# Pre-norm gated scan layer followed by a top-2 mixture of experts

A Trainium2 kernel in raw Bass, and a series of changes to it. Each change is traced through the code, then its result is given.

The kernel normalises the rows, runs a gated scan layer, normalises again into `z_all`, and stores those rows to `z_dram`. It then works through numbered slots: shared-expert slots, six lone slots of 128 rows, and 32 routed slots of 256 rows, with the halves of `x_rows` chosen by slot parity and those of `x_stage` and `y_rows` by the parity of the block number. DVE builds the row lists `idx_x` and `idx_y` with the help of one-hot matmuls, Pool gathers and scatters rows by them, and SP moves weights and sorted rows. PE multiplies, using high and low weight parts in the shared and routed slots, while ACT and DVE round, turn and combine operands. Counting semaphores such as `xT_psum`, `x_put`, `x_ld`, `down_free` and `wlo_ready` order the engines, because many buffers share the same SBUF bytes.

## The inputs

The reference program's inputs, by name, type and shape:

~~~text
L0_attn_x: float32 [4, 1024, 256]
L0_attn_w_qkva: float32 [768, 256]
L0_attn_gamma: float32 [256]
L0_ffn_router_w: float32 [7, 256]
L0_ffn_w_gate: float32 [7, 256, 1024]
L0_ffn_w_up: float32 [7, 256, 1024]
L0_ffn_w_down: float32 [7, 1024, 256]
L0_ffn_sw_gate: float32 [1, 256, 1024]
L0_ffn_sw_up: float32 [1, 256, 1024]
L0_ffn_sw_down: float32 [1, 1024, 256]
~~~

## The kernel

This version passes the check below. Parts that the changes do not touch are left out, as marked.

~~~python
from contextlib import ExitStack
import concourse.bass as bass
from concourse import mybir
F32 = mybir.dt.float32
F32R = mybir.dt.float32r
I32 = mybir.dt.int32
ALU = mybir.AluOpType
ACT = mybir.ActivationFunctionType
AX_X = mybir.AxisListType.X
P = 128
SLOT = 256
EPS = 1e-5
TINY2 = 1e-24
LOWEST = -3.0e38
def preln_scan_moe_kernel(nc, x, w_qkva, gamma, router_w, w_gate, w_up, w_down,
                          sw_gate, sw_up, sw_down, out):
    B, S, D = x.shape
    E, _, H = w_gate.shape
    N = B * S
    TILES = N // P
    CH = 512
    CT = CH // P
    NC = N // CH
    KD = D // P
    JH = H // P
    EP = 8
    TOP = 2
    ST = SLOT // P
    SHARED = N // SLOT
    SBN = 6
    SA = SHARED - SBN
    BLOCKS = (TOP * N + E * (P - 1)) // P
    NS = E - 1
    ROUTED = (BLOCKS - NS + 1) // 2
    FULL = ROUTED * SLOT
    THR = N // P
    COLS = NS + ROUTED * ST
    FIRST_LONE = 9
    LATE = 12
    R0 = SA + NS
    LONES = [n for n in range(FIRST_LONE, R0) if n != LATE]
    assert len(LONES) == NS and R0 % 2 == 0
    assert NS % 2 == 0 and ROUTED % 2 == 0 and COLS >= BLOCKS and (BLOCKS - E) // 2 < ROUTED
    GT = 8
    CHUNKS = TOP * TILES // GT
    PAIRS = JH // 2
    WPART = KD * H
    assert B == 4 and S == 2 * CH and KD == 2 and WPART == JH * D and SBN % 2 == 0 and E < EP
    x_t = x.rearrange("b (k p) d -> p (b k) d", p=P)
    out_t = out.rearrange("b (k p) d -> p (b k) d", p=P)
    z_dram = nc.dram_tensor("z_rows", [N, D], F32).ap()
    sorted_dram = nc.dram_tensor("sorted_rows", [COLS * P, D], F32).ap()
    y_dram = nc.dram_tensor("expert_rows", [TOP * N + COLS * P, D], F32).ap()
    BK = 32
    NBK = P // BK
    LD = 16 * NBK
    def piece_of(dram, n, size, a):
        v = dram.rearrange("(s b j) (a c) -> s a j b c", b=size // BK, j=BK, a=NBK)
        return v[bass.ds(n, 1), a].rearrange("s j b c -> (s j) b c")
    def rows_of(dram, slot):
        return dram.rearrange("(s t p) d -> s p t d", p=P, t=ST)[bass.ds(slot, 1)].rearrange(
            "a p t d -> p (a t) d")
    with ExitStack() as ctx:
        base = [(nc.sbuf_base + 31) // 32 * 32]
        def place(name, shape, dtype=F32, at=None):
            free = 4
            for n in shape[1:]:
# ... lines 68 to 71 left out
            return nc.alloc_sbuf_tensor_at(name, shape, dtype, offset=at), at
        def sb(name, shape, dtype=F32, at=None):
            return place(name, shape, dtype, at)[0]
        resid = sb("resid", [P, TILES, D])
        raw = sb("raw", [P, 3, WPART])
        w_both, w_hi, w_lo, w_at = [], [], [], []
        for b in range(2):
            t, at = place(f"w_both{b}", [P, 2, 3, WPART], F32R)
            w_both.append(t)
            w_hi.append(t[:, 0])
            w_lo.append(t[:, 1])
            w_at.append(at)
        h_hi, h_at = place("h_hi", [P, JH, SLOT], F32R)
        h_lo = sb("h_lo", [P, JH, SLOT], F32R)
# ... lines 86 to 92 left out
        h32_early = sb("h32_early", [P, 2, 2, SLOT], at=y_at)
        z_all = sb("z_all", [P, TILES, D], at=w_at[1])
        hT_at = w_at[1] + 4 * TILES * D
        hT_hi = sb("hT_hi", [P, 2, KD, CH], F32R, at=hT_at)
        hT_lo = sb("hT_lo", [P, 2, KD, CH], F32R, at=hT_at + 8 * KD * CH)
# ... lines 98 to 108 left out
        incl = sb("incl", [P, EP, TILES], at=hT_at + 8 * KD * CH)
        cmp = sb("cmp", [P, EP, THR], at=hT_at + 8 * KD * CH + 1024)
        owner_c = sb("owner_c", [1, ROUTED, E], at=hT_at + 8 * KD * CH + 2048)
        spill_c = sb("spill_c", [1, NS, E], at=hT_at + 8 * KD * CH + 2048 + 4 * ROUTED * EP)
        spill = sb("spill", [1, 3, EP], at=hT_at + 8 * KD * CH + 2048 + 4 * (ROUTED + NS) * EP)
        halves, odd, o_incl, o_base, lone_at, lone_to = (
            sb(n, [P, EP], at=hT_at + 12 * KD * CH + 4 * EP * i)
            for i, n in enumerate(("halves", "odd", "o_incl", "o_base", "lone_at", "lone_to")))
        spill_to = sb("spill_to", [P, 1], at=hT_at + 12 * KD * CH + 24 * EP)
        w_spare = [sb("w_spare0", [P, 3, WPART], at=w_at[1]), sb("w_spare1", [P, 3, WPART], at=w_at[1] + 12 * WPART)]
        w_lone = [raw, w_spare[0], w_spare[1], raw, w_spare[0], w_spare[1]]
        w_first = sb("w_first", [P, 3, WPART], at=w_at[0] + 12 * WPART)
        assert len(w_lone) == NS
        xs_lone = sb("xs_lone", [P, 2, KD, SLOT], at=xs_at)
        h_lone = sb("h_lone", [P, JH, SLOT], at=h_at)
        hot_lo = sb("hot_lo", [P, 2, GT, P], F32R, at=w_at[1])
        hot_val = sb("hot_val", [P, 2, GT, 2, P], F32R, at=w_at[1] + 8 * GT * P)
        hot_hi = sb("hot_hi", [P, GT, COLS], at=w_at[1] + 24 * GT * P)
        pos_lo = sb("pos_lo", [P, TOP, TILES], at=w_at[1] + 24 * GT * P + 4 * GT * COLS)
        pos_hi = sb("pos_hi", [P, TOP, TILES], at=w_at[1] + 24 * GT * P + 4 * GT * COLS + 4 * TOP * TILES)
        rows_f = sb("rows_f", [P, 2, COLS], at=w_at[1] + 24 * GT * P + 4 * GT * COLS + 8 * TOP * TILES)
        assert 24 * GT * P + 4 * GT * COLS + 8 * TOP * TILES + 8 * COLS <= 4 * TILES * D and COLS <= P
        got = sb("got", [P, 2, ST + 4, TOP, D], at=w_at[1])
        ident = sb("ident", [P, P])
        below = sb("below", [P, P])
        ones = sb("ones", [P, P])
        count_i = sb("count_i", [P, P + 1], I32, at=w_at[0])
        count_f = sb("count_f", [P, P])
        lane = sb("lane", [P, 1])
        eps = sb("eps", [P, CT])
        power = sb("power", [P, CT])
        r_nat = sb("r_nat", [E, D])
# ... lines 141 to 157 left out
        DESC, SLOTS = iota_f[:, 0:EP], iota_f[0:1, EP:EP + ROUTED]
        assert EP + ROUTED <= 48
        logits = sb("logits", [P, TILES, EP])
        first = sb("first", [P, TOP, TILES, EP])
        tmp = sb("tmp", [P, TILES, EP])
        count = sb("count", [P, EP, TILES])
        keep = sb("keep", [P, EP, TILES])
        top = sb("top", [P, TOP, TILES])
        col = sb("col", [P, TILES])
        gap = sb("gap", [P, TILES])
        mix_w = sb("mix_w", [P, TOP, TILES])
        n_slots = sb("n_slots", [P, EP])
        s_incl = sb("s_incl", [P, EP])
        s_base = sb("s_base", [P, EP])
        pos_f = sb("pos_f", [P, TILES])
        pos_i = sb("pos_i", [P, TILES], I32)
        idx_x = sb("idx_x", [P, COLS], I32)
        idx_y = sb("idx_y", [P, COLS], I32)
        owner_f = sb("owner_f", [1, NS + ROUTED])
        owner = sb("owner", [1, NS + ROUTED], I32)
        assert base[0] <= nc.sbuf_usable_end, base[0]
        ps = ctx.enter_context(nc.psum_tensor("ps", [P, 8, 512], F32))
        def sem(name):
            return ctx.enter_context(nc.semaphore(name))
# ... lines 182 to 205 left out
        hT_split = sem("hT_split")
        a_psum, kv_psum, q_psum = sem("a_psum"), sem("kv_psum"), sem("q_psum")
        a_ready = sem("a_ready")
        y_ready = sem("y_ready")
        o_ready = sem("o_ready")
        o_psum = sem("o_psum")
        res_ready = sem("res_ready")
        scaled2 = sem("scaled2")
        z_ready = sem("z_ready")
        z_out = [sem(f"z_out{g}") for g in range(NC)]
        z_ld = sem("z_ld")
        zT_psum = sem("zT_psum")
        zT_ready = sem("zT_ready")
        lg_psum = sem("lg_psum")
        lg_ready = sem("lg_ready")
        hot_clear = sem("hot_clear")
        hot_made = sem("hot_made")
        hot_used = sem("hot_used")
        listed = sem("listed")
        hot = sem("hot")
        pre_psum = sem("pre_psum")
        gap_ready = sem("gap_ready")
        mix_ready = sem("mix_ready")
        routed = sem("routed")
        y_free = sem("y_free")
        gath = [sem("gath0"), sem("gath1")]
        x_put = [sem("x_put0"), sem("x_put1")]
        x_ld = [sem("x_ld0"), sem("x_ld1")]
        xT_psum = sem("xT_psum")
        xhi_ready = sem("xhi_ready")
        x_split = sem("x_split")
# ... lines 237 to 251 left out
        PARTS = (2, 1, 0)
        PART_BANKS = (0, 1, 6)
        WARM = (14, 4)
        NB0 = R0 + ROUTED
        def slot_of(i):
            return LONES[i] if i < NS else R0 + i - NS
        def lones_before(n):
            return sum(k < n for k in LONES)
        def blocks_of(i):
            return 1 if i < NS else ST
        def col_of(i):
            return i if i < NS else NS + (i - NS) * ST
        def signals(i):
            return 16 * sum(blocks_of(k) for k in range(i % 2, i + 1, 2))
        LISTED = 3 + CHUNKS // 2
        assert LISTED == FIRST_LONE - 2
        OTHERS = 4
        GR = ST + OTHERS
        MIXES = TOP * GR
        T0 = SA * ST
        assert (SBN - 1) * OTHERS == T0
        def h32_of(par, early):
            return h32_early[:, par, :, :] if early else ps[:, 7, :].rearrange("p (j n) -> p j n", j=2)
        block = ctx.enter_context(nc.Block())
        def raw_rows(gate, up, down):
            return (gate.rearrange("(p k) h -> p k h", p=P), up.rearrange("(p k) h -> p k h", p=P),
                    down.rearrange("(j p) d -> p j d", p=P))
# ... lines 279 to 281 left out
        def parts_of(w):
            return [w[:, 0, :].rearrange("p (k h) -> p k h", k=KD),
                    w[:, 1, :].rearrange("p (k h) -> p k h", k=KD),
                    w[:, 2, :].rearrange("p (j d) -> p j d", j=JH)]
        @block.sync
        def _(sp):
# ... lines 288 to 297 left out
            def load_x(n, slot, dram, par):
                sp.wait_ge(xT_psum, n + 1)
                for a in range(NBK):
                    sp.dma_start(x_rows[a * BK:(a + 1) * BK, par, :, :], piece_of(dram, slot, SLOT, a)
                                 ).then_inc(x_ld[par], 16)
# ... lines 303 to 305 left out
            def store_z(g):
                sp.wait_ge(z_ready, g + 1)
                sp.dma_start(z_v[g], z_all[:, g * CT:(g + 1) * CT, :]).then_inc(z_out[g], 16)
            for g in range(NC - 1):
                store_z(g)
                sp.wait_ge(z_out[g], 16)
                if g >= 1:
                    sp.wait_ge(zT_ready, g)
# ... lines 314 to 321 left out
            def load_w(sources, m):
                for k in (1, 0, 2):
                    sp.wait_ge(wlo_ready[k], m)
                    sp.dma_start(raw_v[k], sources[k]).then_inc(raw_in[k], 16)
            def rows_of_expert(i):
                e = sp.value_load(owner[0:1, bass.ds(i, 1)], min_val=0, max_val=E - 1)
                def of(w):
                    return w[bass.ds(e, 1)].rearrange("a r c -> (a r) c")
                return raw_rows(of(w_gate), of(w_up), of(w_down))
            def load_expert(r, m):
                load_w(rows_of_expert(r + NS), m)
            def load_all(i, dst, signals):
                sources = rows_of_expert(i)
                for k in (1, 0, 2):
                    sp.dma_start(parts_of(dst)[k], sources[k]).then_inc(signals[k], 16)
            def put_x(i):
                sp.wait_ge(gath[i % 2], signals(i))
                if i < NS:
                    sp.dma_start(sorted_dram[i * P:(i + 1) * P], x_stage[:, i % 2, 0, :]).then_inc(x_put[i % 2], 16)
                else:
                    sp.dma_start(rows_of(sorted_dram, i - NS + NS // ST), x_stage[:, i % 2, :, :]
                                 ).then_inc(x_put[i % 2], 16)
            def load_sorted(i):
                n = slot_of(i)
                sp.wait_ge(xT_psum, n + 1)
                sp.wait_ge(x_put[i % 2], 16 * (i // 2 + 1))
                for a in range(NBK):
                    if i < NS:
                        sp.dma_start(x_rows[a * BK:(a + 1) * BK, n % 2, 0:P // BK, :], piece_of(sorted_dram, i, P, a)
                                     ).then_inc(x_ld[n % 2], 16)
                    else:
                        sp.dma_start(x_rows[a * BK:(a + 1) * BK, n % 2, :, :],
                                     piece_of(sorted_dram, i - NS + NS // ST, SLOT, a)).then_inc(x_ld[n % 2], 16)
            def load_lone(i):
                if i >= 3:
                    sp.wait_ge(down_psum, slot_of(i - 3) + 2)
                load_all(i, w_lone[i], (lone_in[i], lone_in[i], lone_down_in[i]))
            def put_pair(r, par, nth):
                sp.wait_ge(gath[par], nth)
                sp.dma_start(rows_of(sorted_dram, r + NS // ST), x_stage[:, par, :, :]).then_inc(x_put[par], 16)
            def load_pair(r, par, nth):
                sp.wait_ge(x_put[par], nth)
                for a in range(NBK):
                    sp.dma_start(x_rows[a * BK:(a + 1) * BK, par, :, :],
                                 piece_of(sorted_dram, r + NS // ST, SLOT, a)).then_inc(x_ld[par], 16)
            store_z(NC - 1)
            sp.wait_ge(z_out[NC - 1], 16)
            for u in range(2):
                load_x(2 + u, 2 + u, z_dram, u)
            for n in range(4, FIRST_LONE):
                load_x(n, n, z_dram, n % 2)
            sp.wait_ge(listed, 1)
            for i in range(2):
                put_x(i)
                load_sorted(i)
            for k in range(3):
                sp.wait_ge(wlo_ready[k], 1)
            sp.wait_ge(routed, 1)
            load_lone(0)
            for i in range(2, 4):
                put_x(i)
            load_lone(1)
            load_sorted(2)
            load_lone(2)
            load_x(LATE, SA - 1, z_dram, LATE % 2)
            load_lone(3)
            load_sorted(3)
            put_x(4)
            load_lone(4)
            put_x(5)
            load_sorted(4)
            load_lone(5)
            load_sorted(5)
            put_x(NS)
            sp.wait_ge(down_psum, LATE + 2)
            load_all(NS, w_first, first_in)
            load_sorted(NS)
            put_x(NS + 1)
            sp.wait_ge(down_psum, slot_of(3) + 2)
            load_expert(1, 1)
            sp.wait_ge(xT_psum, slot_of(NS + 1) + 1)
            P0 = 16 * (NS // 2)
            with sp.Fori(0, ROUTED // 2 - 1) as i:
                load_pair(i * 2 + 1, 1, i * 16 + (P0 + 16))
                put_pair(i * 2 + 2, 0, i * (16 * ST) + (P0 + 32 * ST))
                load_expert(i * 2 + 2, i * 2 + 3)
                load_pair(i * 2 + 2, 0, i * 16 + (P0 + 32))
                put_pair(i * 2 + 3, 1, i * (16 * ST) + (P0 + 32 * ST))
                load_expert(i * 2 + 3, i * 2 + 4)
            load_pair(ROUTED - 1, 1, P0 + 8 * ROUTED)
            load_w(raw_rows(sw_gate[0], sw_up[0], sw_down[0]), ROUTED + 1)
            for u in range(2):
                load_x(NB0 + u, SA + u, z_dram, u)
            def store(j, others=OTHERS):
                sp.wait_ge(mixed, j * MIXES + TOP * (ST + others))
                if others:
                    t0 = j * OTHERS
# ... lines 419 to 422 left out
                sp.dma_start(out_t[:, bass.ds(t0, ST), :], resid[:, bass.ds(t0, ST), :]).then_inc(outs, 16)
            y_of = y_dram[0:TOP * N].rearrange("(k t p) d -> p k t d", k=TOP, p=P)
            def load_got(j, u, others=OTHERS):
                for k in range(TOP):
                    sp.dma_start(got[:, u, 0:ST, k, :], y_of[:, k, bass.ds(j * ST + T0, ST), :]
                                 ).then_inc(got_in[u], 16)
# ... lines 429 to 443 left out
        def _(pool):
            made = [0]
            def own(ins):
                made[0] += 1
                ins.then_inc(pool_step, 1)
            def step(ins):
                own(ins)
                pool.wait_ge(pool_step, made[0])
# ... lines 452 to 467 left out
            pool.tensor_copy(count_f[:, :], count_i[:, 0:P]).then_inc(consts, 1)
            pool.tensor_copy(lane[:, :], count_i[:, P:P + 1]).then_inc(consts, 1)
            def inv_sqrt(out, a):
                step(pool.tensor_tensor(out, a, power[:, :], ALU.pow))
            def scales1(g):
# ... lines 473 to 478 left out
                step(pool.tensor_tensor(p_len[:, :], mv1[:, ts, 0], scale1[:, ts], ALU.mult))
                pool.tensor_scalar(bias1[:, ts], p_len[:, :], -1.0, None, ALU.mult
                                   ).then_inc(scaled1, 1)
                pool.wait_ge(scaled1, g + 1)
            def scales2(g):
                ts = slice(g * CT, (g + 1) * CT)
                pool.wait_ge(mv2_ready, g + 1)
                step(pool.tensor_tensor(p_var[:, :], mv2[:, ts, 1], eps[:, :], ALU.add))
                inv_sqrt(scale2[:, ts], p_var[:, :])
                step(pool.tensor_tensor(p_len[:, :], mv2[:, ts, 0], scale2[:, ts], ALU.mult))
                pool.tensor_scalar(bias2[:, ts], p_len[:, :], -1.0, None, ALU.mult
                                   ).then_inc(scaled2, 1)
                pool.wait_ge(scaled2, g + 1)
            def split_lo(k, m, buf, source=raw):
                pool.wait_ge(whi_ready[k], m + 1)
                pool.tensor_tensor(w_lo[buf][:, k, :], source[:, k, :], w_hi[buf][:, k, :].bitcast(F32),
                                   ALU.subtract).then_inc(wlo_ready[k], 1)
            pool.wait_ge(pool_step, made[0])
            for g in range(3):
                scales1(g)
            for g in range(NC):
                if g >= 1:
                    scales2(g - 1)
                if g + 3 < NC:
                    scales1(g + 3)
                if 4 <= g < 7:
                    split_lo(g - 4, 0, 0)
            scales2(NC - 1)
            for g in range(NC):
                pool.wait_ge(z_out[g], 16)
            pool.wait_ge(zT_psum, 1)
            pool.memset(hot_val[:, :, :, :, :].bitcast(F32), 0.0).then_inc(hot_clear, 1)
            def gather_x(i):
                if i >= NS + 2:
                    pool.wait_ge(xT_psum, slot_of(i) + 1)
                if i >= 2:
                    pool.wait_ge(x_put[i % 2], 16 * (i // 2))
                for t in range(blocks_of(i)):
                    c = col_of(i) + t
                    pool.indirect_dma_start(
                        x_stage[:, i % 2, t, :], None, z_dram,
                        bass.IndirectOffsetOnAxis(ap=idx_x[:, c:c + 1], axis=0),
                        bounds_check=N - 1).then_inc(gath[i % 2], 16)
            def scatter_y(i):
                if i >= 1:
                    pool.wait_ge(y_out[(i - 1) % 2], signals(i - 1))
                    pool.sem_inc(y_free, 1)
                pool.wait_ge(down_free, slot_of(i) + 2)
                for t in range(blocks_of(i)):
                    c = col_of(i) + t
                    pool.indirect_dma_start(
                        y_dram, bass.IndirectOffsetOnAxis(ap=idx_y[:, c:c + 1], axis=0),
                        y_rows[:, i % 2, t, :], None, bounds_check=TOP * N + COLS * P - 1).then_inc(y_out[i % 2], 16)
            pool.wait_ge(listed, 1)
            for i in range(4):
                gather_x(i)
            pool.wait_ge(listed, 2)
            for i in range(2):
                scatter_y(i)
                gather_x(i + 4)
            scatter_y(2)
            gather_x(NS)
            gather_x(NS + 1)
            scatter_y(3)
            split_lo(0, 1, 0, w_first)
            scatter_y(4)
            split_lo(2, 1, 0, w_first)
            scatter_y(5)
            split_lo(0, 2, 1)
            gather_x(NS + 2)
            for r in range(ROUTED):
                if r:
                    scatter_y(NS + r - 1)
                split_lo(2, r + 2, 1 - r % 2)
                if r + 3 < ROUTED:
                    gather_x(NS + r + 3)
                if r + 3 <= ROUTED + 1:
                    split_lo(0, r + 3, r % 2)
            scatter_y(NS + ROUTED - 1)
        @block.scalar
        def _(act):
            for k, (dst, src) in enumerate((
                    (g_nat[:, :], gamma.rearrange("(k p) -> k p", p=P)),
                    (r_nat[:, :], router_w))):
                act.dma_start(dst, src).then_inc(small_in, 16)
            def h_rows(g):
                act.wait_ge(scaled1, g + 1)
                for t in range(g * CT, (g + 1) * CT):
                    last = act.activation(z_all[:, t, :], resid[:, t, :], ACT.Identity,
                                          scale=scale1[:, t:t + 1], bias=bias1[:, t:t + 1])
                last.then_inc(h_ready1, 1)
# ... lines 570 to 581 left out
            def x_hi(n, par):
                act.wait_ge(xT_psum, n + 3)
                act.activation(xs_hi[:, par, :, :], ps[:, 6, :].rearrange("p (k n) -> p k n", k=KD),
                               ACT.Copy).then_inc(xhi_ready, 1)
            def z_rows(g):
                act.wait_ge(scaled2, g + 1)
                for t in range(g * CT, (g + 1) * CT):
                    last = act.activation(z_all[:, t, :], resid[:, t, :], ACT.Identity,
                                          scale=scale2[:, t:t + 1], bias=bias2[:, t:t + 1])
                last.then_inc(z_ready, 1)
# ... lines 592 to 598 left out
            def zT_copy():
                act.wait_ge(zT_psum, 1)
                act.wait_ge(zT_ready, NC - 1)
                act.activation(zT[NC - 1][:, :, :], ps[:, 0:2, :], ACT.Copy).then_inc(zT_ready, 1)
# ... lines 603 to 629 left out
            def round_half(k, buf, source, half):
                cols = slice(half * WPART // 2, (half + 1) * WPART // 2)
                ins = act.activation(w_hi[buf][:, k, cols], source[:, k, cols], ACT.Copy)
                if half:
                    ins.then_inc(whi_ready[k], 1)
            def round_w(k, buf, load, half):
                if half == 0:
                    act.wait_ge(raw_in[k], load)
                round_half(k, buf, raw, half)
            def round_first(k, half):
                act.wait_ge(first_in[k], 16)
                round_half(k, 0, w_first, half)
            def lone(i, between=()):
# ... lines 643 to 656 left out
                act.activation(y_rows[:, i % 2, 0, :], ps[:, 4, 0:D], ACT.Copy).then_inc(down_free, 1)
            def slot(n, u, r=None, down=None, gate_up=None, last=False, early=False, between=()):
                for p in range(PAIRS):
                    q = n * PAIRS + p
# ... lines 661 to 697 left out
            def second_up(half):
                if half == 0:
                    act.wait_ge(down_psum, slot_of(4) + 2)
                round_w(1, 1, 32, half)
            lone(5, between={0: lambda: round_first(2, 0), 1: lambda: round_first(2, 1),
# ... lines 703 to 719 left out
        def _(pe):
# ... lines 721 to 755 left out
            def turn_last_z():
                pe.wait_ge(z_ready, NC)
                pe.wait_ge(gated, 5)
                for kd in range(KD):
                    for k in range(CT):
                        z = z_all[:, (NC - 1) * CT + k, :].rearrange("p (i k) -> p k i", k=KD)
                        last = pe.transpose(ps[:, kd, k * P:(k + 1) * P], z[:, kd], ident[:, :])
                last.then_inc(zT_psum, 1)
            def route(g, bank):
                pe.wait_ge(zT_ready, g + 1)
# ... lines 766 to 825 left out
                project(g, 0, one, q_psum)
            def last_back():
                turn_back(NC - 1, 4)
            def last_routes(g):
                pe.wait_ge(res_ready, NC - 1)
                route(g, 7)
            def ranks():
                pe.wait_ge(hot, 1)
                flat = tmp[:, :, :].rearrange("p t e -> p (t e)")
                pe.matmul(ps[:, 7, 0:TILES * EP], below[:, :], flat, start=True, stop=True)
                pe.matmul(ps[:, 7, TILES * EP:2 * TILES * EP], ones[:, :], flat, start=True, stop=True
                          ).then_inc(pre_psum, 1)
            def list_part(c):
                pe.wait_ge(hot_made, c + 1)
                for i in range(GT):
                    last = pe.matmul(ps[:, 7, 0:2 * P], hot_lo[:, c % 2, i, :],
                                     hot_val[:, c % 2, i, :, :].rearrange("p v c -> p (v c)"),
                                     start=c == 0 and i == 0, stop=c == CHUNKS - 1 and i == GT - 1)
                last.then_inc(hot_used, 1)
            def slot(n, u, buf, m=None, between=(), down=None, skip=NS):
                pe.wait_ge(x_split, n - skip + 1)
                if m is not None:
                    for k in range(2):
                        pe.wait_ge(wlo_ready[k], m + 1)
                both, hi, lo = w_both[buf], w_hi[buf], w_lo[buf]
                for p in range(PAIRS):
                    q = n * PAIRS + p
                    pe.wait_ge(gated, q + 1)
                    for j in (2 * p, 2 * p + 1):
                        if j - 1 in between:
                            between[j - 1]()
# ... lines 857 to 865 left out
                if JH - 1 in between:
                    between[JH - 1]()
                if m is not None:
                    pe.wait_ge(wlo_ready[2], m + 1)
                if down is None:
                    pe.wait_ge(down_free, n + 1)
                else:
                    pe.wait_ge(res_ready, NC)
                for p in range(PAIRS):
                    pe.wait_ge(h_ready, (n - skip) * PAIRS + (p + 3))
                    for j in (2 * p, 2 * p + 1):
                        for t in range(ST):
# ... lines 878 to 881 left out
                            last = pe.matmul(ps[:, 4 + t, 0:D], h_lo[:, j, t * P:(t + 1) * P],
                                             hi[:, 2, j * D:(j + 1) * D],
                                             start=False, stop=j == JH - 1)
                    if p == 0 and down is not None:
                        down()
                last.then_inc(down_psum, 1)
            def lone(i):
                n = slot_of(i)
                u = n % 2
                w = w_lone[i]
                pe.wait_ge(xT_psum, n + 3)
                pe.wait_ge(lone_in[i], 32)
                for p in range(PAIRS):
# ... lines 895 to 939 left out
        def _(dve):
# ... lines 941 to 944 left out
            def step(ins):
                made[0] += 1
                ins.then_inc(dve_step, 1)
                dve.wait_ge(dve_step, made[0])
# ... lines 949 to 959 left out
            def settle(g, stats, mv, signal):
                for k in range(CT):
                    last = dve.bn_aggr(mv[:, g * CT + k, :], stats[:, k, :])
                last.then_inc(signal, 1)
                dve.wait_ge(signal, g + 1)
            def statistics(g, stats, mv, signal):
                collect(g, stats, signal)
                settle(g, stats, mv, signal)
            def collect1(g):
                if g >= 1:
                    dve.wait_ge(x_in[g], 16)
                collect(g, stats1, mv1_taken)
# ... lines 972 to 977 left out
            def statistics1(g):
                collect1(g)
                settle1(g)
            def first_rows():
                dve.wait_ge(scaled1, 1)
                for t in range(CT):
                    dve.tensor_scalar(z_all[:, t, :], resid[:, t, :], mv1[:, t, 0:1], scale1[:, t:t + 1],
                                      ALU.subtract, ALU.mult).then_inc(h_first, 1)
            def first_lo(kd, rounded, signal):
                dve.wait_ge(rounded, 1)
                dve.tensor_tensor(hT_lo[:, 0, kd, :], ps[:, 4 + kd, :], hT_hi[:, 0, kd, :].bitcast(F32),
                                  ALU.subtract).then_inc(signal, 1)
# ... lines 990 to 1002 left out
            def statistics2(g):
                dve.wait_ge(res_ready, g + 1)
                statistics(g, stats2, mv2, mv2_ready)
# ... lines 1006 to 1013 left out
            def take_logits(g, bank):
                dve.wait_ge(lg_psum, g + 1)
                dve.tensor_copy(logits[:, g * CT:(g + 1) * CT, 0:E],
                                ps[:, bank, 0:CT * EP].rearrange("p (k e) -> p k e", e=EP)[:, :, 0:E]
                                ).then_inc(lg_ready, 1)
# ... lines 1019 to 1031 left out
            def times_q(g):
                c, q = g % 2, 2 + 2 * (g % 2)
                dve.wait_ge(q_psum, g + 1)
                dve.tensor_tensor(y_sb[:, c, :, :], ps[:, q:q + 2, :], y_sb[:, c, :, :], ALU.mult
                                  ).then_inc(o_ready, 1)
            def turn_x(par, nth):
                dve.wait_ge(x_ld[par], nth)
                for k in range(KD):
                    half = ps[:, 6, k * SLOT:(k + 1) * SLOT]
                    last = dve.transpose(half.rearrange("p (b j) -> p b j", j=BK),
                                         x_rows[:, par, :, :].rearrange("p b (i k) -> p k b i", k=KD)[:, k])
                last.then_inc(xT_psum, 1)
            def turn_lone(par, nth):
                dve.wait_ge(x_ld[par], nth)
                for k in range(KD):
                    last = dve.transpose(xs_lone[:, par, k, 0:P].rearrange("p (b j) -> p b j", j=BK),
                                         x_rows[:, par, 0:P // BK, :].rearrange("p b (i k) -> p k b i", k=KD)[:, k])
                last.then_inc(xT_psum, 1)
            def x_lo(n, par):
                dve.wait_ge(xhi_ready, n + 1)
                dve.tensor_tensor(xs_lo[:, par, :, :], ps[:, 6, :].rearrange("p (k n) -> p k n", k=KD),
                                  xs_hi[:, par, :, :].bitcast(F32), ALU.subtract).then_inc(x_split, 1)
            def prepare_lo(nth, part):
                dve.wait_ge(wT_rounded, nth + 1)
                dve.tensor_tensor(wT_lo[:, part, :, :], wT_32[:, part, :, :],
                                  wT_hi[:, part, :, :].bitcast(F32), ALU.subtract).then_inc(wT_split, 1)
# ... lines 1058 to 1097 left out
            def over_experts(a):
                return a.unsqueeze(2).broadcast_to([P, TILES, EP])
# ... lines 1100 to 1127 left out
            def rank_blocks():
                step(dve.tensor_scalar(n_slots[:, :], incl[:, :, TILES - 1], 1.0 / P, None, ALU.mult))
                step(dve.tensor_tensor(cmp[:, :, :], n_slots[:, :].unsqueeze(2).broadcast_to([P, EP, THR]),
                                       count_f[:, 0:THR].unsqueeze(1).broadcast_to([P, EP, THR]), ALU.is_gt))
            def rank_halves():
                both = cmp[:, :, :].rearrange("p e (i a) -> p a e i", a=2)
                step(dve.tensor_reduce(n_slots[:, :], both[:, 1], AX_X, ALU.add))
                step(dve.tensor_reduce(halves[:, :], both[:, 0], AX_X, ALU.add))
                step(dve.tensor_tensor(odd[:, :], halves[:, :], n_slots[:, :], ALU.subtract))
# ... lines 1137 to 1167 left out
            def find_alone():
                step(dve.tensor_tensor(alone, tmp[:, :, :],
                                       lone_at[:, :].unsqueeze(1).broadcast_to([P, TILES, EP]), ALU.is_ge))
                step(dve.scalar_tensor_tensor(out=over, in0=tmp[:, :, :], scalar=float(FULL), in1=alone,
                                              op0=ALU.is_ge, op1=ALU.is_gt))
            def move_alone():
                step(dve.tensor_tensor(alone, alone,
                                       lone_to[:, :].unsqueeze(1).broadcast_to([P, TILES, EP]), ALU.mult))
                step(dve.tensor_tensor(tmp[:, :, :], tmp[:, :, :], alone, ALU.add))
            def move_spilled():
                step(dve.scalar_tensor_tensor(out=tmp[:, :, :], in0=over, scalar=spill_to[:, 0:1],
                                              in1=tmp[:, :, :], op0=ALU.mult, op1=ALU.add))
            def shift():
                step(dve.tensor_scalar(tmp[:, :, :], tmp[:, :, :], float(P * NS), None, ALU.add))
            def pick(k):
                step(dve.tensor_tensor(first[:, k, :, :], first[:, k, :, :], tmp[:, :, :], ALU.mult))
                step(dve.tensor_reduce(pos_f[:, :], first[:, k, :, :], AX_X, ALU.add))
            def halves_of(k):
# ... lines 1186 to 1188 left out
                step(dve.tensor_copy(pos_hi[:, k, :], pos_i[:, :]))
                step(dve.scalar_tensor_tensor(out=pos_lo[:, k, :], in0=pos_hi[:, k, :], scalar=-float(P),
                                              in1=pos_f[:, :], op0=ALU.mult, op1=ALU.add))
            def owners():
# ... lines 1193 to 1202 left out
                step(dve.tensor_tensor(turn, lone_no, o_incl[0:1, EP - 1:EP].broadcast_to([1, NS]), ALU.subtract))
                step(dve.tensor_scalar(late, turn, 0.5, float(ROUTED), ALU.mult, ALU.add))
                step(dve.tensor_tensor(spill_c[:, :, :],
                                       s_incl[0:1, 0:E].unsqueeze(1).broadcast_to([1, NS, E]),
                                       late.unsqueeze(2).broadcast_to([1, NS, E]), ALU.is_le))
                step(dve.tensor_reduce(late, spill_c[:, :, :], AX_X, ALU.add))
                step(dve.tensor_tensor(late, late, own, ALU.subtract))
                step(dve.scalar_tensor_tensor(out=late, in0=turn, scalar=0.0, in1=late,
                                              op0=ALU.is_ge, op1=ALU.mult))
                step(dve.tensor_tensor(owner_f[:, 0:NS], own, late, ALU.add))
                step(dve.tensor_scalar(owner_f[:, :], owner_f[:, :], float(E - 1), None, ALU.min))
                dve.tensor_copy(owner[:, :], owner_f[:, :]).then_inc(routed, 1)
            def wide(a, n):
                return a.unsqueeze(2).broadcast_to([P, GT, n])
            def counts(n):
                return count_f[:, 0:n].unsqueeze(1).broadcast_to([P, GT, n])
            def hot_rows(c):
                k, t0 = c // (TILES // GT), c % (TILES // GT) * GT
                if c == 0:
                    dve.wait_ge(hot_clear, 1)
                if c >= 2:
                    dve.wait_ge(hot_used, c - 1)
                step(dve.tensor_tensor(hot_lo[:, c % 2, :, :], counts(P), wide(pos_lo[:, k, t0:t0 + GT], P),
                                       ALU.is_equal))
            def hot_cols(c):
                k, t0 = c // (TILES // GT), c % (TILES // GT) * GT
                step(dve.tensor_tensor(hot_hi[:, :, :], counts(COLS), wide(pos_hi[:, k, t0:t0 + GT], COLS),
                                       ALU.is_equal))
                step(dve.tensor_scalar(hot_val[:, c % 2, :, 0, 0:COLS], hot_hi[:, :, :], lane[:, 0:1], None,
                                       ALU.mult))
                step(dve.tensor_tensor(hot_val[:, c % 2, :, 1, 0:COLS], hot_hi[:, :, :],
                                       wide(count_f[:, k * TILES + t0 + 1:k * TILES + t0 + GT + 1], COLS),
                                       ALU.mult))
                dve.sem_inc(hot_made, 1)
            def take_lists():
                dve.wait_ge(hot_used, CHUNKS)
                step(dve.tensor_scalar(rows_f[:, 0, :], ps[:, 7, P:P + COLS], float(P), -float(P),
                                       ALU.mult, ALU.add))
                step(dve.tensor_tensor(rows_f[:, 0, :], ps[:, 7, 0:COLS], rows_f[:, 0, :], ALU.add))
                step(dve.tensor_scalar(rows_f[:, 1, :], rows_f[:, 0, :], float(N), -float(N), ALU.is_ge, ALU.mult))
                step(dve.tensor_tensor(rows_f[:, 1, :], rows_f[:, 1, :], rows_f[:, 0, :], ALU.add))
                step(dve.tensor_scalar(rows_f[:, 1, :], rows_f[:, 1, :], 0.0, None, ALU.max))
                dve.tensor_copy(idx_x[:, :], rows_f[:, 1, :]).then_inc(listed, 1)
            def take_targets():
                dve.wait_ge(listed, 1)
                step(dve.tensor_scalar(rows_f[:, 1, :], count_f[:, 0:COLS], float(P), float(TOP * N + P),
                                       ALU.mult, ALU.add))
                step(dve.tensor_tensor(rows_f[:, 1, :], rows_f[:, 1, :], lane[:, 0:1].broadcast_to([P, COLS]),
                                       ALU.add))
                step(dve.scalar_tensor_tensor(out=rows_f[:, 1, :], in0=rows_f[:, 0, :], scalar=0.0,
                                              in1=rows_f[:, 1, :], op0=ALU.is_lt, op1=ALU.mult))
                step(dve.tensor_tensor(rows_f[:, 0, :], rows_f[:, 0, :], rows_f[:, 1, :], ALU.add))
                dve.tensor_copy(idx_y[:, :], rows_f[:, 0, :]).then_inc(listed, 1)
            def mix(j, k, ps_, first_of=False):
                u = j % 2
# ... lines 1258 to 1260 left out
                for p in ps_:
# ... lines 1262 to 1265 left out
                    dve.scalar_tensor_tensor(out=row, in0=got[:, u, p, k:k + 1, :],
                                             scalar=mix_w[:, k, t:t + 1], in1=row,
                                             op0=ALU.mult, op1=ALU.add).then_inc(mixed, 1)
            def split_lo(k, m, buf, source=raw):
                for half in range(2):
                    split_half(k, m, buf, source, half)
            def split_half(k, m, buf, source, half):
# ... lines 1273 to 1276 left out
                if half:
                    ins.then_inc(wlo_ready[k], 1)
            def slot(n, u, nth, up=None, routed=False, shared=None, back=None, early=False, between=(), skip=NS, turn=None):
                for p in range(PAIRS):
                    q = n * PAIRS + p
# ... lines 1282 to 1307 left out
                if shared is not None:
                    dve.wait_ge(down_psum, n + 2)
                    if back is not None:
                        dve.wait_ge(mixed, back * MIXES + TOP * (GR if back < SBN - 1 else ST))
                    rows = resid[:, shared * ST:shared * ST + ST, :]
                    dve.tensor_tensor(rows, ps[:, 4:6, 0:D], rows, ALU.add).then_inc(half_added, 1)
# ... lines 1314 to 1340 left out
            def choices():
                take_logits(NC - 1, 7)
                for k in range(TOP):
                    choose(k)
            def logits_and_z():
                take_logits(NC - 3, 7)
                turn_z(NC - 2)
# ... lines 1348 to 1350 left out
            def bases_and_places():
                rank_bases()
                places()
            def rows_of_first():
                shift()
                pick(0)
                halves_of(0)
# ... lines 1358 to 1361 left out
            def lists(n):
                c = 2 * (n - 3)
                hot_cols(c)
                hot_rows(c + 1)
                hot_cols(c + 1)
# ... lines 1367 to 1394 left out
            slot(NB0 - 1, 1, LD * (B0 + 1), routed=True)
            dve.wait_ge(mix_ready, TOP)
            for j in range(SBN):
                n = NB0 + j
                slot(n, j % 2, LD * (n // 2 + 1 + n % 2) if j < SBN - 1 else None, shared=SA + j, back=j)
_INS = ['L0_attn_x', 'L0_attn_w_qkva', 'L0_attn_gamma', 'L0_ffn_router_w', 'L0_ffn_w_gate',
        'L0_ffn_w_up', 'L0_ffn_w_down', 'L0_ffn_sw_gate', 'L0_ffn_sw_up', 'L0_ffn_sw_down']
def kernel(**inputs):
# ... lines 1403 to 1408 left out
    for name in _INS:
        a = _np.ascontiguousarray(inputs[name])
        arrays[f"in_{name}_dram"] = a
        args.append(nc.dram_tensor(f"in_{name}_dram", a.shape, _mybir.dt.from_np(a.dtype), kind="ExternalInput").ap())
    shape = inputs['L0_attn_x'].shape
    args.append(nc.dram_tensor("out_0_dram", shape, _mybir.dt.float32, kind="ExternalOutput").ap())
# ... lines 1415 to 1418 left out
~~~

## The check

Each version is built for the chip and then run in the instruction-level simulator with its race detector on. The run must end, and the outputs must be finite and agree with the reference within bounds. A version can fail by a data race (a PSUM bank conflict among them), a semaphore race, a deadlock, NaN or inf, wrong values, a read of memory that it has not written, or a refusal by the build. The simulator fills memory that was never written with NaN and refuses most reads of bytes that still belong to an earlier tile.

## Change 1, to the kernel above

~~~diff
--- before.py
+++ after.py
@@ -3,6 +3,7 @@
 from concourse import mybir
 F32 = mybir.dt.float32
 F32R = mybir.dt.float32r
+BF16 = mybir.dt.bfloat16
 I32 = mybir.dt.int32
 ALU = mybir.AluOpType
 ACT = mybir.ActivationFunctionType
@@ -121,8 +122,9 @@
         assert len(w_lone) == NS
         xs_lone = sb("xs_lone", [P, 2, KD, SLOT], at=xs_at)
         h_lone = sb("h_lone", [P, JH, SLOT], at=h_at)
-        hot_lo = sb("hot_lo", [P, 2, GT, P], F32R, at=w_at[1])
-        hot_val = sb("hot_val", [P, 2, GT, 2, P], F32R, at=w_at[1] + 8 * GT * P)
+        assert P <= 256 and TOP * TILES < 256 and COLS % 2 == 0
+        hot_lo = sb("hot_lo", [P, 2, GT, P], BF16, at=w_at[1])
+        hot_val = sb("hot_val", [P, 2, GT, 2, COLS], BF16, at=w_at[1] + 8 * GT * P)
         hot_hi = sb("hot_hi", [P, GT, COLS], at=w_at[1] + 24 * GT * P)
         pos_lo = sb("pos_lo", [P, TOP, TILES], at=w_at[1] + 24 * GT * P + 4 * GT * COLS)
         pos_hi = sb("pos_hi", [P, TOP, TILES], at=w_at[1] + 24 * GT * P + 4 * GT * COLS + 4 * TOP * TILES)
@@ -218,7 +220,6 @@
         zT_ready = sem("zT_ready")
         lg_psum = sem("lg_psum")
         lg_ready = sem("lg_ready")
-        hot_clear = sem("hot_clear")
         hot_made = sem("hot_made")
         hot_used = sem("hot_used")
         listed = sem("listed")
@@ -506,8 +507,6 @@
             scales2(NC - 1)
             for g in range(NC):
                 pool.wait_ge(z_out[g], 16)
-            pool.wait_ge(zT_psum, 1)
-            pool.memset(hot_val[:, :, :, :, :].bitcast(F32), 0.0).then_inc(hot_clear, 1)
             def gather_x(i):
                 if i >= NS + 2:
                     pool.wait_ge(xT_psum, slot_of(i) + 1)
@@ -542,10 +541,10 @@
             scatter_y(3)
             split_lo(0, 1, 0, w_first)
             scatter_y(4)
+            gather_x(NS + 2)
             split_lo(2, 1, 0, w_first)
             scatter_y(5)
             split_lo(0, 2, 1)
-            gather_x(NS + 2)
             for r in range(ROUTED):
                 if r:
                     scatter_y(NS + r - 1)
@@ -838,7 +837,7 @@
             def list_part(c):
                 pe.wait_ge(hot_made, c + 1)
                 for i in range(GT):
-                    last = pe.matmul(ps[:, 7, 0:2 * P], hot_lo[:, c % 2, i, :],
+                    last = pe.matmul(ps[:, 7, 0:2 * COLS], hot_lo[:, c % 2, i, :],
                                      hot_val[:, c % 2, i, :, :].rearrange("p v c -> p (v c)"),
                                      start=c == 0 and i == 0, stop=c == CHUNKS - 1 and i == GT - 1)
                 last.then_inc(hot_used, 1)
@@ -1219,7 +1218,9 @@
             def hot_rows(c):
                 k, t0 = c // (TILES // GT), c % (TILES // GT) * GT
                 if c == 0:
-                    dve.wait_ge(hot_clear, 1)
+                    for g in range(NC):
+                        dve.wait_ge(z_out[g], 16)
+                    dve.wait_ge(zT_psum, 1)
                 if c >= 2:
                     dve.wait_ge(hot_used, c - 1)
                 step(dve.tensor_tensor(hot_lo[:, c % 2, :, :], counts(P), wide(pos_lo[:, k, t0:t0 + GT], P),
@@ -1228,15 +1229,15 @@
                 k, t0 = c // (TILES // GT), c % (TILES // GT) * GT
                 step(dve.tensor_tensor(hot_hi[:, :, :], counts(COLS), wide(pos_hi[:, k, t0:t0 + GT], COLS),
                                        ALU.is_equal))
-                step(dve.tensor_scalar(hot_val[:, c % 2, :, 0, 0:COLS], hot_hi[:, :, :], lane[:, 0:1], None,
+                step(dve.tensor_scalar(hot_val[:, c % 2, :, 0, :], hot_hi[:, :, :], lane[:, 0:1], None,
                                        ALU.mult))
-                step(dve.tensor_tensor(hot_val[:, c % 2, :, 1, 0:COLS], hot_hi[:, :, :],
+                step(dve.tensor_tensor(hot_val[:, c % 2, :, 1, :], hot_hi[:, :, :],
                                        wide(count_f[:, k * TILES + t0 + 1:k * TILES + t0 + GT + 1], COLS),
                                        ALU.mult))
                 dve.sem_inc(hot_made, 1)
             def take_lists():
                 dve.wait_ge(hot_used, CHUNKS)
-                step(dve.tensor_scalar(rows_f[:, 0, :], ps[:, 7, P:P + COLS], float(P), -float(P),
+                step(dve.tensor_scalar(rows_f[:, 0, :], ps[:, 7, COLS:2 * COLS], float(P), -float(P),
                                        ALU.mult, ALU.add))
                 step(dve.tensor_tensor(rows_f[:, 0, :], ps[:, 7, 0:COLS], rows_f[:, 0, :], ALU.add))
                 step(dve.tensor_scalar(rows_f[:, 1, :], rows_f[:, 0, :], float(N), -float(N), ALU.is_ge, ALU.mult))
~~~

The change makes `hot_lo` and `hot_val` BF16, narrows `hot_val` and the list matmul to `COLS` columns per half, replaces Pool's memset and `hot_clear` with DVE waits, and issues `gather_x(NS + 2)` earlier. Two things are to be checked: whether `xT_psum` reaches the count `gather_x(NS + 2)` awaits without later Pool work, and whether every value stored in `hot_lo` and `hot_val` is exact in BF16.

`gather_x(NS + 2)` has i = 8, slot 18, and awaits `xT_psum` at 19 and `x_put[0]` at 64. `x_hi` awaits n + 3 for slot n, so 19 is slot 16's turn. Its rows come from `load_sorted(NS)` after `put_x(NS)`, which needs `gath[0]` at 80: gathers 0, 2, 4 and 6, all earlier on Pool. The three Pool calls now behind it give `wlo_ready[2]` = 2, `y_free` = 7 and `wlo_ready[0]` = 3. PE's `slot` asks for such weight counts only behind `x_split`, hence behind the turn, and `y_free` = 7 returns `y_rows[:, 0]` for slot 16's output. SP's waits up to `load_sorted(NS)` ask for `wlo_ready` at 1 at most, so the turn needs none of the three.

`hot_lo` holds the 0 or 1 of `ALU.is_equal`. `hot_val` holds that value times `lane`, at most 127, or times a count from 1 to 64. BF16 represents every integer up to 256, so all are exact. `hot_cols` writes all 70 columns of both halves, so the 140 that `list_part` reads need no memset. DVE's waits on `z_out` and `zT_psum` replace `hot_clear`.

Verdict: it passes the check.

Result: the version passed the check.

## Change 2, to the kernel above

~~~diff
--- before.py
+++ after.py
@@ -399,7 +399,6 @@
             put_x(NS + 1)
             sp.wait_ge(down_psum, slot_of(3) + 2)
             load_expert(1, 1)
-            sp.wait_ge(xT_psum, slot_of(NS + 1) + 1)
             P0 = 16 * (NS // 2)
             with sp.Fori(0, ROUTED // 2 - 1) as i:
                 load_pair(i * 2 + 1, 1, i * 16 + (P0 + 16))
~~~

The change removes SP's wait on `xT_psum` for `slot_of(NS + 1) + 1`, which stood between `load_expert(1, 1)` and the `Fori` loop. Two things are to be checked: whether the first `load_pair` writes `x_rows` only after DVE has turned `slot_of(NS - 1)` out of the same half, and whether the `x_ld[1]` count awaited for that slot can come only from its own load.

`slot_of(NS - 1)` is slot 15, and slot 17 follows it in `x_rows[:, 1]`. Slot n's turn brings `xT_psum` to n + 3, as the waits in `x_hi` and in PE's `lone` show, so slot 15's turn is marked by 18. The highest count SP still awaits before the `Fori` is 17, in `load_sorted(NS)`, which marks slot 14. `down_psum` at 15 speaks of slot 13, and `load_expert(1, 1)` asks only for `wlo_ready` at 1. The first `load_pair` awaits `x_put[1]` at 64, from `put_x(NS + 1)`, and `gather_x` tests `if i >= NS + 2`, so i = 7 awaits no turn. Nothing orders this write of `x_rows[:, 1]` after DVE's read of slot 15.

Each load adds `LD` = 64 to `x_ld[1]`, so slot 15, the eighth odd slot, needs 512. `load_sorted(5)` starts at 448, with slot 13 turned. Its four increments of 16 and those of `load_pair` share the semaphore, but `load_pair` awaits `x_put[1]` at 64 from `put_x(NS + 1)`, which SP queues behind those four. An increment follows its data, so the unordered overwrite is met first.

Verdict: it fails with a data race.

Result: the version failed with a data race.

~~~text
RaceCondition: Single-core race (core 0)
WRITE(x_rows_58) without proper synchronization with prior op READ(x_rows_58) which is DVE instruction #496, but this WRITE is only synchronized with DVE instructions through #493. The current op is SDMA packets on HWDGE queue of SP (qSPDynamicHW) engines 0,1,2,3,4,5,6,7,8,9,10,11,12,13,14,15 (#151 on engine 0).
Prior Instruction I-6745 : DVE StreamTranspose wait:S[x_ld1]>=512 out=[dt.float32@xs_lone_93_set+512:[[1024, 128], [1, 128]]] in=[dt.float32@x_rows_58_set+512:[[1024, 128], [2, 128]]] 
[cut]
~~~

## Change 3, to the kernel above

~~~diff
--- before.py
+++ after.py
@@ -532,7 +532,6 @@
             pool.wait_ge(listed, 1)
             for i in range(4):
                 gather_x(i)
-            pool.wait_ge(listed, 2)
             for i in range(2):
                 scatter_y(i)
                 gather_x(i + 4)
~~~

The change removes Pool's wait for `listed` to reach 2, so that `scatter_y(0)` is held by its wait on `down_free` alone. Two things are to be checked: whether DVE's copy into `idx_y` in `take_targets` is complete before DVE's work on `slot_of(0)`, and whether `down_free` can reach `slot_of(0) + 2` only through that work.

`take_targets` ends with `dve.tensor_copy(idx_y[:, :], rows_f[:, 0, :])`. `rows_f` starts 27328 bytes above `w_at[1]`, in the area that `w_spare0` and `w_spare1` divide and `load_lone(1)` and `load_lone(2)` overwrite. From DVE, SP has by then awaited `listed` at 1, `routed` at 1 and `xT_psum` at 12; `wlo_ready` at 1 comes from Pool's first `split_lo` calls, which precede its memset and so all the list work. Its `gath` waits cover gathers 0 to 3, issued ahead of the removed line. The kernel above overwrites `rows_f` safely, so the copy precedes one of those DVE signals; VectorE's queue is strict FIFO, says the Trainium skill's page "PSUM — Partial Sum Buffer". PE's `lone(0)` awaits `xT_psum` at 12 and `lone_in[0]` at 32, which `load_lone(0)` raises after SP's other two waits. `idx_y` is complete before slot 9's products begin.

PE's `slot` awaits `down_free` at n + 1, so slot n's copy makes it n + 2, and `scatter_y(0)` awaits 11. ACT's `lone` gives that increment with its copy of `ps[:, 4, 0:D]` into `y_rows`, PE's result for slot 9. Thus 11 lies behind `idx_y`.

Verdict: it passes the check.

Result: the version passed the check.

## Change 4, to the kernel above

~~~diff
--- before.py
+++ after.py
@@ -384,22 +384,17 @@
             load_sorted(2)
             load_lone(2)
             load_x(LATE, SA - 1, z_dram, LATE % 2)
-            load_lone(3)
-            load_sorted(3)
-            put_x(4)
-            load_lone(4)
-            put_x(5)
-            load_sorted(4)
-            load_lone(5)
-            load_sorted(5)
-            put_x(NS)
+            for i in range(3, NS):
+                load_lone(i)
+                put_x(i)
+                load_sorted(i)
             sp.wait_ge(down_psum, LATE + 2)
             load_all(NS, w_first, first_in)
+            put_x(NS)
             load_sorted(NS)
-            put_x(NS + 1)
             sp.wait_ge(down_psum, slot_of(3) + 2)
             load_expert(1, 1)
-            sp.wait_ge(xT_psum, slot_of(NS + 1) + 1)
+            put_x(NS + 1)
             P0 = 16 * (NS // 2)
             with sp.Fori(0, ROUTED // 2 - 1) as i:
                 load_pair(i * 2 + 1, 1, i * 16 + (P0 + 16))
@@ -509,7 +504,7 @@
             pool.wait_ge(zT_psum, 1)
             pool.memset(hot_val[:, :, :, :, :].bitcast(F32), 0.0).then_inc(hot_clear, 1)
             def gather_x(i):
-                if i >= NS + 2:
+                if i >= NS:
                     pool.wait_ge(xT_psum, slot_of(i) + 1)
                 if i >= 2:
                     pool.wait_ge(x_put[i % 2], 16 * (i // 2))
~~~

The change rewrites SP's calls for the later lone blocks as a loop, moves `put_x(NS)` and `put_x(NS + 1)` later, and moves SP's wait on `xT_psum` into `gather_x` for `i >= NS`. Two things are to be checked: whether `x_put[1]` counts exactly one put of `x_stage` for each odd `i`, and whether `xT_psum` reaches what `gather_x(NS + 1)` awaits without `scatter_y(3)`.

SP keeps `for i in range(2, 4):` with `put_x(i)`, and the new `for i in range(3, NS):` calls `put_x(3)` again. Both calls copy `x_stage[:, 1, 0, :]` to `sorted_dram[i * P:(i + 1) * P]` with i = 3, add 16 to `x_put[1]`, and await `gath[1]` at 32, which the first call already saw. Between them SP awaits `x_put[0]`, `xT_psum` and `down_psum`, but its highest wait on `x_put[1]` is 16, in `load_sorted(1)`; the first write's count is 32. The Trainium skill's page "DMA: Bandwidth & Descriptors" says that one queue does not order two DMAs' writes. The two writes of the same rows are unordered.

The repeat also lets `x_put[1]` reach 48 before `put_x(5)` lands, which is what `load_sorted(5)` awaits; the repeated write is issued earlier and is met first.

`gather_x(NS + 1)` awaits `xT_psum` at 18, slot 15's turn, whose rows come from gather 5. `scatter_y(3)` adds only to `y_free` and `y_out`, and its `y_free` = 5 is first awaited at the end of ACT's `lone(4)`, behind the `silu_ready` counts that the turn needs. The failure is the repeated put.

Verdict: it fails with a data race.

Result: the version failed with a data race.

~~~text
RaceCondition: Single-core race (core 0)
WRITE(sorted_rows) without proper synchronization with prior op WRITE(sorted_rows) that updates x_put1 to 32, but this WRITE only waited on x_put1 >= 16. Both are SDMA packets (numbered per (queue, engine) ring, over the whole run, in the order their producers registered them): prior is packets on HWDGE queue of SP (qSPDynamicHW) engines 0,1,2,3,4,5,6,7,8,9,10,11,12,13,14,15 (#101 on engine 0); current is packets on HWDGE queue of SP (qSPDynamicHW) engines 0,1,2,3,4,5,6,7,8,9,10,11,12,13,14,15 (#119 on engine 0): same ring (engine 0), but no packet from #101 up to (not including) #119 carries  [cut]
[cut]
~~~
